# A change to a kernel

A Trainium2 kernel in Tile for eight cores. Each change is traced through the code before it is run; then its result is given, and at the end why.

## The inputs

From the reference program:

~~~python
kernel_name = 'mk_decoder_postln_d1_seqx_r8_d9b96c'
~~~

The reference program's inputs, by name, type and shape, before any split over the cores:

~~~text
x: bfloat16 [1, 1024, 128]
ctx_1024: bfloat16 [1, 6404, 128]
L0_attn_U: bfloat16 [128, 32]
L0_xattn_Wq: bfloat16 [128, 128]
L0_xattn_bq: bfloat16 [128]
L0_xattn_Wk: bfloat16 [128, 128]
L0_xattn_bk: bfloat16 [128]
L0_xattn_Wv: bfloat16 [128, 128]
L0_xattn_bv: bfloat16 [128]
L0_xattn_Wo: bfloat16 [128, 128]
L0_xattn_bo: bfloat16 [128]
L0_ffn_clip_x: bfloat16 [1]
L0_ffn_clip_down: bfloat16 [1]
L0_ffn_w_gate: bfloat16 [352, 128]
L0_ffn_w_up: bfloat16 [352, 128]
L0_ffn_w_down: bfloat16 [128, 352]
~~~

## The kernel

This version passes the check below.

~~~python
import math
import concourse.tile as tile
import concourse.bass as bass
from concourse import mybir
from concourse.masks import make_identity
F32 = mybir.dt.float32
BF = mybir.dt.bfloat16
HF = mybir.dt.float16
I32 = mybir.dt.int32
I8 = mybir.dt.int8
ACT = mybir.ActivationFunctionType
ALU = mybir.AluOpType
AX = mybir.AxisListType
T = 1024
D = 128
S = 6404
H = 16
NT = 50
NL = S - NT * 128
FI = 352
EPS = 1e-5
MAGIC = 12582912.0
QMAX = 127.0
LOGIT_SAFE = 60.0
def input_shard_spec():
    return {}
def kernel(tc, ins, outs):
    nc = tc.nc
    x, ctx, U = ins["x"], ins["ctx_1024"], ins["L0_attn_U"]
    out = outs[0]
    groups = [list(range(8))]
    PE, VE, SC, PO, SP = nc.tensor, nc.vector, nc.scalar, nc.gpsimd, nc.sync
    ET = mybir.EngineType
    with tc.sbuf_pool(name="const", bufs=1) as cp, tc.sbuf_pool(name="work", bufs=1) as wp, \
            tc.sbuf_pool(name="roll", bufs=4) as rp, tc.psum_pool(name="psacc", bufs=1) as pa, \
            tc.manual_schedule(engines={ET.PE, ET.Activation, ET.DVE, ET.SP}):
        def st(shape, dt, name, pool=wp, **kw):
            return pool.tile(shape, dt, name=name, **kw)
        xall = st([128, 8, D], BF, "xall")
        x_v = x[0, :, :].rearrange("(p n) d -> p n d", p=128)
        SP.dma_start(out=xall[:, 0:4, :], in_=x_v[:, 0:4, :])
        u_sb = st([D, 32], BF, "u_sb")
        SC.dma_start(out=u_sb[:], in_=U[:, :])
        SP.dma_start(out=xall[:, 4:8, :], in_=x_v[:, 4:8, :])
        wts = {}
        for nm in ("Wk", "Wq", "Wv", "Wo"):
            wts[nm] = st([D, D], BF, nm)
        cols = st([D, 3], BF, "cols")
        ctx_sb = st([128, NT, D], BF, "ctx_sb")
        ctx_v = ctx[0, 0:NT * 128, :].rearrange("(p n) d -> p n d", p=128)
        chunks = [(c * 4, min(4, NT - c * 4)) for c in range((NT + 3) // 4)]
        bo_row = st([1, D], BF, "bo_row")
        clips = st([1, 2], BF, "clips")
        ctx_l = st([32, D], BF, "ctx_l")
        wg_sb = st([128, 3, D], BF, "wg_sb")
        wu_sb = st([128, 3, D], BF, "wu_sb")
        wd_sb = st([D, FI], BF, "wd_sb")
        def load_w(nm):
            SP.dma_start(out=wts[nm][:], in_=ins["L0_xattn_" + nm][:, :])
        def load_col(i, nm):
            SP.dma_start(out=cols[:, i:i + 1], in_=ins["L0_xattn_" + nm][:].unsqueeze(1))
        def load_ctx(a, b):
            SP.dma_start(out=ctx_sb[:, a:b, :], in_=ctx_v[:, a:b, :])
        load_ctx(0, 4)
        load_w("Wk")
        load_w("Wq")
        load_col(0, "bq")
        load_col(1, "bk")
        load_w("Wv")
        load_ctx(4, 12)
        load_ctx(12, 31)
        load_ctx(31, 50)
        load_w("Wo")
        load_col(2, "bv")
        SP.dma_start(out=ctx_l[0:NL, :], in_=ctx[0, NT * 128:S, :])
        SP.dma_start(out=ctx_l[NL:32, :], in_=ctx[0, S - 32:S - NL, :])
        SP.dma_start(out=bo_row[:], in_=ins["L0_xattn_bo"][:].unsqueeze(0))
        SP.dma_start(out=clips[:, 0:1], in_=ins["L0_ffn_clip_x"][:].unsqueeze(0))
        SP.dma_start(out=clips[:, 1:2], in_=ins["L0_ffn_clip_down"][:].unsqueeze(0))
        for w_sb, nm in ((wg_sb, "w_gate"), (wu_sb, "w_up")):
            w = ins["L0_ffn_" + nm]
            SP.dma_start(out=w_sb[:, 0:2, :], in_=w[0:256, :].rearrange("(c p) d -> p c d", p=128))
            SP.dma_start(out=w_sb[0:96, 2, :], in_=w[256:352, :])
        SP.dma_start(out=wd_sb[:], in_=ins["L0_ffn_w_down"][:, :])
        zrow = st([1, 512], BF, "zrow", cp)
        VE.memset(zrow[:], 0.0)
        SC.preload_act_table_set("natural_log_exp_and_others")
        pid_pe = PE.partition_id()
        eps = st([128, 1], F32, "eps", cp)
        VE.memset(eps[:], EPS)
        identb = st([128, 128], BF, "identb", cp)
        make_identity(nc, identb[:])
        ja = st([96, T], BF, "ja")
        VE.memset(ja[:], -1.0)
        xaug = st([128, 8, D + 1], BF, "xaug")
        PO.memset(xaug[:, :, D:D + 1], 1.0)
        pidx = st([128, 4], I32, "pidx", cp)
        PO.iota(pidx[:], pattern=[[0, 4]], base=0, channel_multiplier=1)
        hidx = st([128, 4], I32, "hidx", cp)
        PO.iota(hidx[:], pattern=[[8, 4]], base=0, channel_multiplier=0)
        VE.tensor_scalar(pidx[:], pidx[:], 24, None, op0=ALU.bitwise_and)
        hmask = st([128, 4], F32, "hmask", cp)
        VE.tensor_tensor(hmask[:], pidx[:], hidx[:], op=ALU.is_equal)
        VE.tensor_scalar(hmask[:], hmask[:], 1.0 / math.sqrt(8.0), None, op0=ALU.mult)
        bidx = st([128, H], I32, "bidx", cp)
        PO.iota(bidx[:], pattern=[[-8, H]], base=0, channel_multiplier=1)
        ident = st([128, 128], F32, "ident", cp)
        ones_row = st([1, 128], F32, "ones_row", cp)
        VE.memset(ones_row[:], 1.0)
        for w_sb in (wg_sb, wu_sb):
            PO.memset(w_sb[96:128, 2, :], 1.0)
        pid_ve = VE.partition_id()
        kT = st([128, NT * 128], HF, "kT")
        vt = st([128, NT, H, 16], HF, "vt")
        u3 = st([D, 3, 32], BF, "u3")
        SC.copy(u3[:], u_sb[:].unsqueeze(1).to_broadcast([D, 3, 32]))
        PO.tensor_copy(xaug[:, :, 0:D], xall[:])
        identh = st([128, 128], HF, "identh", cp)
        PO.tensor_copy(identh[:], identb[:])
        bcol = st([128, 3], F32, "bcol", cp)
        PO.tensor_copy(bcol[:, 0:2], cols[:, 0:2])
        bqm = st([128, 4], F32, "bqm", cp)
        PO.tensor_scalar(bqm[:], hmask[:], bcol[:, 0:1], None, op0=ALU.mult)
        PO.memset(vt[:, 0:4, :, 8:9], 1.0)
        PO.memset(vt[:, 4:16, :, 8:9], 1.0)
        PO.memset(vt[:, 16:NT, :, 8:9], 1.0)
        PO.tensor_copy(ident[:], identb[:])
        wof = st([128, 128], F32, "wof")
        PO.tensor_copy(wof[:], wts["Wo"][:])
        PO.tensor_copy(bcol[:, 2:3], cols[:, 2:3])
        bof = st([1, 128], F32, "bof")
        PO.tensor_copy(bof[:], bo_row[:])
        def prep_chunk(c, tile3):
            t0, n = chunks[c]
            tp = tile3(0, [128, 4, 128], BF, "tp")
            for i in range(n):
                PE.transpose(tp[:, i, :], ctx_sb[:, t0 + i, :], identb[:])
            cT = st([128, 4, 128], BF, "cT", rp)
            VE.tensor_copy(cT[:, 0:n, :], tp[:, 0:n, :])
            yield 1
            kp = tile3(1, [128, 4, 128], F32, "kp")
            PE.matmul(kp[:, 0:n, :], wts["Wk"][:], cT[:, 0:n, :], start=True, stop=True)
            VE.tensor_scalar(kT[:, t0 * 128:(t0 + n) * 128], kp[:, 0:n, :], bcol[:, 1:2], None, op0=ALU.add)
            yield 1
            vp = tile3(2, [128, 4, 128], F32, "vp")
            for i in range(n):
                PE.matmul(vp[:, i, :], cT[:, i, :], wts["Wv"][:], start=True, stop=True)
            VE.tensor_copy(vt[:, t0:t0 + n, :, 0:8], vp[:, 0:n, :].rearrange("p n (h d) -> p n h d", d=8))
            key_max(c, kT[:, t0 * 128:(t0 + n) * 128])
            yield 1
        kmx = st([128, len(chunks) + 1], F32, "kmx")
        def key_max(c, keys):
            VE.tensor_reduce(kmx[:, c:c + 1], keys, axis=AX.XY if len(keys.shape) == 3 else AX.X, op=ALU.max,
                             apply_absolute_value=True)
        kl = st([128, 4, 32], HF, "kl")
        vl = st([128, H, 16], HF, "vl")
        def layernorm(dst, src, name):
            stats = st([128, 6], F32, name + "_st")
            VE.bn_stats(stats[:], src)
            mv = st([128, 2], F32, name + "_mv")
            VE.bn_aggr(mv[:], stats[:])
            rstd = st([128, 2], F32, name + "_rs")
            SC.activation(rstd[:, 0:1], mv[:, 1:2], ACT.Ln, bias=eps[:])
            SC.activation(rstd[:, 1:2], rstd[:, 0:1], ACT.Exp, scale=-0.5)
            VE.tensor_scalar(dst, src, mv[:, 0:1], rstd[:, 1:2], op0=ALU.subtract, op1=ALU.mult)
            return mv, rstd
        acc = pa.tile([128, 4, 128], F32, name="acc")
        PE.matmul(acc[:], zrow[:, 0:128], zrow[:], start=True, stop=False, skip_group_check=True)
        x1 = st([128, D], F32, "x1")
        qb = st([128, 4, 128], HF, "qb")
        with tc.psum_pool(name="ps0", bufs=1) as p0:
            def bank(i, shape, dt, name):
                return p0.tile(shape, dt, name=name, tag="b%d" % i)
            xT = st([128, 8, 128], BF, "xT")
            yc = st([128, 8, 32], BF, "yc")
            ysq = st([128, 8, 32], F32, "ysq")
            nn = st([128, 8], F32, "nn")
            p1 = st([128, 8, 128], BF, "p1")
            tps = [bank(i, [128, 4, 128], BF, "xtp%d" % i) for i in range(2)]
            for n in range(4):
                PE.transpose(tps[0][:, n, :], xall[:, n, :], identb[:])
            VE.tensor_copy(xT[:, 0:4, :], tps[0][:])
            otp = bank(2, [128, 128], BF, "otp")
            PE.transpose(otp[:], xall[:, bass.ds(pid_pe, 1), :].rearrange("p a d -> p (a d)"), identb[:])
            for n in range(4):
                PE.transpose(tps[1][:, n, :], xall[:, 4 + n, :], identb[:])
            xoT = st([128, 128], BF, "xoT")
            SC.copy(xoT[:], otp[:])
            SC.copy(xT[:, 4:8, :], tps[1][:])
            yip = bank(5, [96, 128], F32, "yip")
            ycps = [bank(3 + j, [128, 4, 32], F32, "ycp%d" % j) for j in range(2)]
            yps = [bank(6 - 4 * j, [32, 512], F32, "yp%d" % j) for j in range(2)]
            def y_cols(j):
                for n in range(4):
                    PE.matmul(ycps[j][:, n, :], xT[:, 4 * j + n, :], u_sb[:], start=True, stop=True)
                SC.copy(yc[:, 4 * j:4 * j + 4, :], ycps[j][:])
            def y_norm(j):
                VE.tensor_tensor(ysq[:, 4 * j:4 * j + 4, :], yc[:, 4 * j:4 * j + 4, :], yc[:, 4 * j:4 * j + 4, :], op=ALU.mult)
                VE.tensor_reduce(nn[:, 4 * j:4 * j + 4], ysq[:, 4 * j:4 * j + 4, :], axis=AX.X, op=ALU.add, negate=True)
            yi = st([96, 128], BF, "yi")
            ib = st([96, 128], BF, "ib")
            isq = st([96, 128], F32, "isq")
            PE.matmul(yip[:], u3[:], xoT[:], start=True, stop=True)
            VE.tensor_copy(yi[:], yip[:])
            VE.tensor_tensor(isq[:], yi[:], yi[:], op=ALU.mult)
            VE.tensor_copy(ib[:], isq[:])
            VE.tensor_scalar(ib[0:32, :], yi[0:32, :], 2.0, None, op0=ALU.mult)
            VE.tensor_tensor(ib[64:96, :], isq[64:96, :], ib[64:96, :], op=ALU.subtract)
            y_cols(0)
            PE.matmul(yps[0][:], u_sb[:], xT[:, 0:4, :], start=True, stop=True)
            SC.copy(ja[0:32, 0:512], yps[0][:])
            y_norm(0)
            y_cols(1)
            PE.matmul(yps[1][:], u_sb[:], xT[:, 4:8, :], start=True, stop=True)
            VE.tensor_copy(ja[0:32, 512:1024], yps[1][:])
            y_norm(1)
            dps = [bank(j, [128, 4, 128], F32, "dp%d" % j) for j in range(2)]
            ap = bank(2, [128, D + 1], F32, "ap")
            for n in range(8):
                PE.matmul(dps[n // 4][:, n % 4, :], ja[:, n * 128:n * 128 + 128], ib[:], start=True, stop=True)
            ctp = bank(5, [128, 4, 128], BF, "ctp")
            for i in range(4):
                PE.transpose(ctp[:, i, :], ctx_sb[:, i, :], identb[:])
            cT0 = st([128, 4, 128], BF, "cT", rp)
            VE.tensor_copy(cT0[:], ctp[:])
            for n in range(8):
                SC.activation(p1[:, n, :], dps[n // 4][:, n % 4, :], ACT.Exp, bias=nn[:, n:n + 1])
                PE.matmul(ap[:], p1[:, n, :], xaug[:, n, :], start=(n == 0), stop=(n == 7))
            ckp = bank(6, [128, 512], F32, "ckp")
            PE.matmul(ckp[:], wts["Wk"][:], cT0[:], start=True, stop=True)
            cvp = bank(1, [128, 4, 128], F32, "cvp")
            for i in range(4):
                PE.matmul(cvp[:, i, :], cT0[:, i, :], wts["Wv"][:], start=True, stop=True)
            SC.activation(kT[:, 0:512], ckp[:], ACT.Identity, bias=bcol[:, 1:2])
            r1 = st([128, 1], F32, "r1")
            VE.reciprocal(r1[:], ap[:, D:D + 1])
            h1 = st([128, D], F32, "h1")
            VE.scalar_tensor_tensor(h1[:], ap[:, 0:D], r1[:], xall[:, bass.ds(pid_ve, 1), :].rearrange("p a d -> p (a d)"),
                                    op0=ALU.mult, op1=ALU.add)
            x1h = st([128, D], HF, "x1h")
            mv1, rs1 = layernorm(x1h[:], h1[:], "ln1")
            x1p = bank(3, [128, 128], HF, "x1p")
            PE.transpose(x1p[:], x1h[:], identh[:])
            x1T = st([128, 128], HF, "x1T")
            VE.tensor_copy(x1T[:], x1p[:])
            qps = [bank(4 + i, [128, 128], F32, "qp%d" % i) for i in range(2)]
            for i in range(2):
                PE.matmul(qps[i][:], wts["Wq"][:], x1T[:], start=True, stop=True)
            VE.scalar_tensor_tensor(qb[:, 0:2, :], qps[0][:].unsqueeze(1).to_broadcast([128, 2, 128]), bcol[:, 0:1],
                                    hmask[:, 0:2].unsqueeze(2).to_broadcast([128, 2, 128]), op0=ALU.add, op1=ALU.mult)
            for h in (2, 3):
                SC.activation(qb[:, h, :], qps[1][:], ACT.Identity, scale=hmask[:, h:h + 1], bias=bqm[:, h:h + 1])
            SC.copy(vt[:, 0:4, :, 0:8], cvp[:].rearrange("p n (h d) -> p n h d", d=8))
            VE.tensor_scalar(x1[:], h1[:], mv1[:, 0:1], rs1[:, 1:2], op0=ALU.subtract, op1=ALU.mult)
        pp = None
        def ps_p(shape, dt, name):
            return pp.tile(shape, dt, name=name, tag="prep", bufs=1)
        def prep_any(i, shape, dt, name):
            return ps_p(shape, dt, name)
        def prep_left():
            VE.memset(kl[:], 0.0)
            VE.memset(vl[:], 0.0)
            tp = ps_p([128, 32], BF, "tpl")
            PE.transpose(tp[:], ctx_l[:], identb[0:32, 0:32])
            cT = st([128, 32], BF, "cTl")
            VE.tensor_copy(cT[:], tp[:])
            yield 1
            kp = ps_p([128, 32], F32, "kpl")
            PE.matmul(kp[:], wts["Wk"][:], cT[:], start=True, stop=True)
            for g in range(4):
                r = slice(32 * g, 32 * g + 32)
                VE.tensor_scalar(kl[r, g, :], kp[r, :], bcol[r, 1:2], None, op0=ALU.add)
            yield 1
            vp = ps_p([128, 128], F32, "vpl")
            for g in range(4):
                PE.matmul(vp[32 * g:32 * g + 32, :], cT[:], wts["Wv"][:], start=True, stop=True)
            for g in range(4):
                r = slice(32 * g, 32 * g + NL)
                VE.tensor_copy(vl[r, 4 * g:4 * g + 4, 0:8],
                               vp[r, 32 * g:32 * g + 32].rearrange("p (h d) -> p h d", d=8))
                VE.memset(vl[r, 4 * g:4 * g + 4, 8:9], 1.0)
            key_max(len(chunks), kl[:])
            yield 1
        wqT = {}
        wsc = {}
        def prep_ffn_in(nm, w_sb):
            amax = st([128, 3], F32, "amax_" + nm)
            VE.tensor_reduce(amax[:], w_sb[:], axis=AX.X, op=ALU.max, apply_absolute_value=True)
            sc = st([128, 3], F32, "sc_" + nm)
            VE.tensor_scalar(sc[:], amax[:], 1.0 / QMAX, None, op0=ALU.mult)
            inv = st([128, 3], F32, "inv_" + nm)
            VE.reciprocal(inv[:], sc[:])
            wsc[nm] = sc
            yield 1
            qi = st([128, 3, D], F32, "qi_" + nm)
            qib = st([128, 3, D], BF, "qib_" + nm)
            for c in range(3):
                VE.tensor_scalar(qi[:, c, :], w_sb[:, c, :], inv[:, c:c + 1], MAGIC, op0=ALU.mult, op1=ALU.add)
            VE.tensor_scalar(qib[:], qi[:], MAGIC, None, op0=ALU.subtract)
            VE.memset(qib[96:128, 2, :], 0.0)
            yield 1
            yield 1
            wp_ = ps_p([128, 3, 128], BF, "wp_" + nm)
            for c in range(3):
                PE.transpose(wp_[:, c, :], qib[:, c, :], identb[:])
            wqT[nm] = st([128, 3, 128], BF, "wqT_" + nm)
            VE.tensor_copy(wqT[nm][:], wp_[:])
            yield 1
        wdT = st([128, 3, 128], BF, "wdT")
        sdrow = st([128, 128], F32, "sdrow")
        def prep_ffn_out():
            amd = st([128, 1], F32, "amd")
            VE.tensor_reduce(amd[:], wd_sb[:], axis=AX.X, op=ALU.max, apply_absolute_value=True)
            scd = st([128, 1], F32, "scd")
            VE.tensor_scalar(scd[:], amd[:], 1.0 / QMAX, None, op0=ALU.mult)
            invd = st([128, 1], F32, "invd")
            VE.reciprocal(invd[:], scd[:])
            qd = st([128, FI], F32, "qd")
            qdb = st([128, 384], BF, "qdb")
            VE.tensor_scalar(qd[:], wd_sb[:], invd[:], MAGIC, op0=ALU.mult, op1=ALU.add)
            yield 1
            VE.memset(qdb[:, FI:], 0.0)
            VE.tensor_scalar(qdb[:, 0:FI], qd[:], MAGIC, None, op0=ALU.subtract)
            diag = st([128, 128], F32, "diag")
            VE.tensor_scalar(diag[:], ident[:], scd[:], None, op0=ALU.mult)
            onesq = st([128, 128], F32, "onesq", cp)
            VE.memset(onesq[:], 1.0)
            yield 1
            yield 1
            wdp = ps_p([128, 3, 128], BF, "wdp")
            for c in range(3):
                PE.transpose(wdp[:, c, :], qdb[:, c * 128:c * 128 + 128], identb[:])
            VE.tensor_copy(wdT[:], wdp[:])
            yield 1
            sdp = ps_p([128, 128], F32, "sdp")
            PE.matmul(sdp[:], onesq[:], diag[:], start=True, stop=True)
            VE.tensor_copy(sdrow[:], sdp[:])
            yield 1
        sgl = st([1, 2, 128], F32, "sgl")
        x1b = st([128, D], F32, "x1b")
        def prep_rows():
            sg = st([1, 2], F32, "sg")
            SC.activation(sg[:], clips[:], ACT.Exp, scale=-1.0)
            VE.tensor_scalar(sg[:], sg[:], 1.0, QMAX, op0=ALU.add, op1=ALU.mult)
            VE.reciprocal(sg[:], sg[:])
            for i in range(2):
                VE.tensor_scalar(sgl[:, i, :], ones_row[:], sg[:, i:i + 1], None, op0=ALU.mult)
            bvw = st([128, 128], F32, "bvw")
            VE.tensor_copy(bvw[:], bcol[:, 2:3].to_broadcast([128, 128]))
            yield 1
            yield 1
            bp = ps_p([128, 128], F32, "bvo")
            PE.matmul(bp[:], bvw[:], wof[:], start=True, stop=False)
            PE.matmul(bp[:], ones_row[:], bof[:], start=False, stop=True)
            VE.tensor_tensor(x1b[:], bp[:], x1[:], op=ALU.add)
            yield 1
        def steps():
            for c in range(1, len(chunks)):
                yield from prep_chunk(c, prep_any)
                if c == 1:
                    key_max(0, kT[:, 0:512])
                if c == 3:
                    yield from prep_left()
            yield from prep_bound()
        flag = st([1, 1], I32, "flag")
        def prep_bound():
            blk = st([128, H], F32, "blk")
            VE.tensor_scalar(bidx[:], bidx[:], -8, None, op0=ALU.bitwise_and)
            VE.tensor_scalar(blk[:], bidx[:], 0, None, op0=ALU.is_equal)
            qabs = st([128, 128], F32, "qabs")
            VE.tensor_reduce(qabs[:], qb[:].rearrange("p h q -> p q h"), axis=AX.X, op=ALU.max, apply_absolute_value=True)
            kmax = st([128, 1], F32, "kmax")
            VE.tensor_reduce(kmax[:], kmx[:], axis=AX.X, op=ALU.max)
            VE.tensor_scalar(blk[:], blk[:], kmax[:], None, op0=ALU.mult)
            yield 1
            bnp = ps_p([H, 128], F32, "bnp")
            PE.matmul(bnp[:], blk[:], qabs[:], start=True, stop=True)
            bnd = st([H, 1], F32, "bnd")
            VE.tensor_reduce(bnd[:], bnp[:], axis=AX.X, op=ALU.max)
            yield 1
            bnt = ps_p([1, H], F32, "bnt")
            PE.transpose(bnt[:], bnd[:], ident[0:H, 0:H])
            bn1 = st([1, 1], F32, "bn1")
            VE.tensor_reduce(bn1[:], bnt[:], axis=AX.X, op=ALU.max)
            VE.tensor_scalar(flag[:], bn1[:], LOGIT_SAFE, None, op0=ALU.is_gt)
            yield 1
        def steps2():
            yield from prep_ffn_in("g", wg_sb)
            yield from prep_ffn_in("u", wu_sb)
            yield from prep_ffn_out()
            yield from prep_rows()
        accs = st([128, 4, 128], F32, "accs")
        with tc.psum_pool(name="ps1", bufs=1, reuse_waits="tile") as p1_:
            pp = p1_
            def ps_s(shape, dt, name):
                return pp.tile(shape, dt, name=name, tag="s", bufs=2)
            spt = [ps_s([128, 3, 512], F32, "sp"), ps_s([128, 3, 512], F32, "sp")]
            units = [(t, g) for t in range(NT) for g in range(4)]
            batches = [units[i:i + 3] for i in range(0, len(units), 3)]
            batches.insert(30, None)
            def attend(bt, sp_):
                pt = st([128, 3, 4, 128], BF, "pt", rp)
                if bt is None:
                    for g in range(4):
                        PE.matmul(sp_[32 * g:32 * g + 32, 0, :], kl[:, g, :], qb[:], start=True, stop=True)
                    n = 1
                else:
                    for i, (t, g) in enumerate(bt):
                        r = slice(32 * g, 32 * g + 32)
                        PE.matmul(sp_[:, i, :], kT[r, t * 128:t * 128 + 128], qb[r, :, :], start=True, stop=True)
                    n = len(bt)
                SC.activation(pt[:, 0:n, :, :], sp_[:, 0:n, :], ACT.Exp)
                return pt
            def gather(bt, pt):
                if bt is None:
                    todo = [(0, g, vl[:, 4 * g:4 * g + 4, 0:9]) for g in range(4)]
                else:
                    todo = [(i, g, vt[:, t, 4 * g:4 * g + 4, 0:9]) for i, (t, g) in enumerate(bt)]
                for i, g, v in todo:
                    for h in range(4):
                        PE.matmul(acc[32 * h:32 * h + 9, g, :], v[:, h, :], pt[:, i, h, :],
                                  start=False, stop=False, skip_group_check=True)
            def attend_shifted(late):
                def scores(keys, w, dst):
                    sa, sb = ps_s([128, 3, 512], F32, "sqa"), ps_s([128, 3, 512], F32, "sqb")
                    for g in range(4):
                        r = slice(32 * g, 32 * g + 32)
                        for h in range(4):
                            o = sa[:, g, h * w:h * w + w] if g < 3 else sb[:, 0, h * w:h * w + w]
                            PE.matmul(o, qb[r, h, :], keys(r, g), start=True, stop=True)
                    for g in range(4):
                        o = sa[:, g, 0:4 * w] if g < 3 else sb[:, 0, 0:4 * w]
                        VE.tensor_reduce(dst[:, 4 * g:4 * g + 4], o.rearrange("p (h k) -> p h k", h=4), axis=AX.X, op=ALU.max)
                mx = st([128, H], F32, "mx")
                mt = st([128, H], F32, "mt")
                scores(lambda r, g: kl[r, g, :], 32, mx)
                kst = st([128, 128], HF, "kst")
                vst = st([128, H, 16], HF, "vst")
                with tc.For_i(0, NT, 1) as t:
                    VE.tensor_copy(kst[:], kT[:, bass.ds(t * 128, 128)])
                    scores(lambda r, g: kst[r, :], 128, mt)
                    VE.tensor_tensor(mx[:], mx[:], mt[:], op=ALU.max)
                mpad = st([128, 4, 32], F32, "mpad")
                VE.memset(mpad[:], 0.0)
                VE.tensor_scalar(mpad[:, :, 0:4], mx[:].rearrange("p (g k) -> p g k", k=4), -1.0, None, op0=ALU.mult)
                mtp = ps_p([128, 128], F32, "mtp")
                PE.transpose(mtp[:], mpad[:].rearrange("p g j -> p (g j)"), ident[:])
                mT = st([128, 128], BF, "mT")
                VE.tensor_copy(mT[:], mtp[:])
                kmask = st([128, 4], F32, "kmask")
                VE.tensor_reduce(kmask[:], ident[:].rearrange("p (g j) -> p j g", j=32)[:, 0:4, :], axis=AX.X, op=ALU.add)
                rows = st([128, 4, 128], BF, "rows")
                VE.tensor_tensor(rows[:], mT[:].unsqueeze(1).to_broadcast([128, 4, 128]),
                                 kmask[:].unsqueeze(2).to_broadcast([128, 4, 128]), op=ALU.mult)
                ones = st([128, 128], BF, "ones")
                VE.memset(ones[:], 1.0)
                lone = st([128, 4, 32], BF, "lone")
                VE.memset(lone[:], 0.0)
                for g in range(4):
                    VE.memset(lone[32 * g:32 * g + 32, g, :], 1.0)
                PE.matmul(acc[:], zrow[:, 0:128], zrow[:], start=True, stop=False, skip_group_check=True)
                pf = st([128, 3, 4, 128], BF, "pf")
                def collect(units_, pv, v):
                    for i, g in units_:
                        for h in range(4):
                            PE.matmul(acc[32 * h:32 * h + 9, g, :], v(4 * g + h), pv[:, i, h, :],
                                      start=False, stop=False, skip_group_check=True)
                sl_ = ps_s([128, 3, 512], F32, "sfl")
                for g in range(4):
                    PE.matmul(sl_[32 * g:32 * g + 32, 0, :], kl[:, g, :], qb[:], start=True, stop=False)
                    PE.matmul(sl_[32 * g:32 * g + 32, 0, :], lone[:, g, :], rows[:], start=False, stop=True)
                SC.activation(pf[:, 0, :, :], sl_[:, 0, :], ACT.Exp)
                collect([(0, g) for g in range(4)], pf, lambda hd: vl[:, hd, 0:9])
                with tc.For_i(0, NT, 1) as t:
                    VE.tensor_copy(kst[:], kT[:, bass.ds(t * 128, 128)])
                    VE.tensor_copy(vst[:], vt[:, bass.ds(t, 1), :, :].rearrange("p a h d -> p (a h) d"))
                    for gs in ((0, 1, 2), (3,)):
                        sf = ps_s([128, 3, 512], F32, "sf")
                        for i, g in enumerate(gs):
                            r = slice(32 * g, 32 * g + 32)
                            PE.matmul(sf[:, i, :], kst[r, :], qb[r, :, :], start=True, stop=False)
                            PE.matmul(sf[:, i, :], ones[r, :], rows[r, :, :], start=False, stop=True)
                        SC.activation(pf[:, 0:len(gs), :, :], sf[:, 0:len(gs), :], ACT.Exp)
                        collect(list(enumerate(gs)), pf, lambda hd: vst[:, hd, 0:9])
                VE.memset(qb[:], 0.0)
                VE.memset(vt[:], 0.0)
                for pt in late:
                    VE.memset(pt[:], 0.0)
            pend = []
            main, todo = steps(), steps2()
            left = 1
            unsafe = None
            for b, bt in enumerate(batches):
                if b == len(batches) - 3:
                    assert left is None
                    with tc.If(unsafe > 0):
                        attend_shifted([p[1] for p in pend])
                pend.append((bt, attend(bt, spt[b] if b < 2 else ps_s([128, 3, 512], F32, "sp"))))
                if b >= 2:
                    gather(*pend.pop(0))
                if b % 3 != 2 and left is not None:
                    left = next(main, None)
                    if left is None:
                        unsafe = nc.values_load(flag[0:1, 0:1], min_val=0, max_val=1)
                else:
                    next(todo, None)
            for _ in todo:
                pass
            for p in pend:
                gather(*p)
            for g in range(2):
                VE.tensor_copy(accs[:, 2 * g:2 * g + 2, :], acc[:, 2 * g:2 * g + 2, :])
        with tc.psum_pool(name="ps2", bufs=1, reuse_waits="tile") as p2:
            def bk(i, shape, dt, name):
                return p2.tile(shape, dt, name=name, tag="t%d" % i)
            op_ = bk(0, [128, 4, 4, 32], F32, "op")
            for g in range(4):
                PE.transpose(op_[:, g, :, :], accs[:, g, :], ident[:])
            rden = st([128, 4, 4], F32, "rden")
            VE.reciprocal(rden[:], op_[:, :, :, 8])
            on = st([128, 4, 4, 8], F32, "on")
            VE.tensor_tensor(on[:], op_[:, :, :, 0:8], rden[:].unsqueeze(3).to_broadcast([128, 4, 4, 8]), op=ALU.mult)
            oTp = bk(1, [128, 128], F32, "oTp")
            PE.transpose(oTp[:], on[:].rearrange("p g h d -> p (g h d)"), ident[:])
            oT = st([128, 2, 128], BF, "oT")
            VE.tensor_copy(oT[:, 0, :], oTp[:])
            VE.tensor_tensor(oT[:, 1, :], oTp[:], oT[:, 0, :], op=ALU.subtract)
            o2 = bk(2, [128, 128], F32, "o2")
            for i in range(2):
                PE.matmul(o2[:], oT[:, i, :], wts["Wo"][:], start=(i == 0), stop=(i == 1))
            h2 = st([128, D], F32, "h2")
            VE.tensor_tensor(h2[:], o2[:], x1b[:], op=ALU.add)
            x2 = st([128, D], F32, "x2")
            layernorm(x2[:], h2[:], "ln2")
            SC.preload_act_table_set("silu_and_others")
            m_all = [st([1, 8], F32, "m_all%d" % i) for i in range(2)]
            y_all = st([128, 8, D], BF, "y_all")
            with tc.collective(replica_groups=groups, sems=3,
                               shared_outs=[m_all[0][:], m_all[1][:], y_all[:]]) as cc:
                def chip_max(lm, i, b0):
                    lp = bk(b0, [1, 128], F32, "lp%d" % i)
                    PE.transpose(lp[:], lm, ident[:])
                    l1 = st([1, 1], F32, "l1%d" % i)
                    VE.tensor_reduce(l1[:], lp[:], axis=AX.X, op=ALU.max)
                    inc = cc.remote_dma_broadcast_einops(m_all[i][:], l1[:], remote_sem=cc.sems[i], repeat="R p c -> S p (R c)")
                    cc.wait_inc(cc.sems[i], inc, acquire=[m_all[i][:]])
                    bp = bk(b0 + 0, [128, 8], F32, "bp%d" % i)
                    PE.matmul(bp[:], sgl[:, i, :], m_all[i][:], start=True, stop=True)
                    gm = st([128, 2], F32, "gm%d" % i)
                    VE.tensor_reduce(gm[:, 0:1], bp[:], axis=AX.X, op=ALU.max)
                    VE.reciprocal(gm[:, 1:2], gm[:, 0:1])
                    return gm[:, 0:1], gm[:, 1:2]
                lm0 = st([128, 1], F32, "lm0")
                VE.tensor_reduce(lm0[:], x2[:], axis=AX.X, op=ALU.max, apply_absolute_value=True)
                x2p = bk(5, [128, 128], F32, "x2p")
                PE.transpose(x2p[:], x2[:], ident[:])
                x2T = st([128, 128], F32, "x2T")
                SC.copy(x2T[:], x2p[:])
                s_x, i_x = chip_max(lm0[:], 0, 3)
                xq8 = st([128, 128], I8, "xq8")
                VE.tensor_scalar(xq8[:], x2T[:], i_x, None, op0=ALU.mult)
                xq = st([128, 128], BF, "xq")
                VE.tensor_copy(xq[:], xq8[:])
                cg = st([128, 3], F32, "cg")
                VE.tensor_scalar(cg[:], wsc["g"][:], s_x, None, op0=ALU.mult)
                cu = st([128, 3], F32, "cu")
                VE.tensor_scalar(cu[:], wsc["u"][:], s_x, None, op0=ALU.mult)
                gps, ups = [], []
                for c in range(3):
                    gp = bk((0, 1, 4)[c], [128, 128], F32, "gp%d" % c)
                    PE.matmul(gp[:], wqT["g"][:, c, :], xq[:], start=True, stop=True)
                    gps.append(gp)
                    up = bk((5, 6, 2)[c], [128, 128], F32, "up%d" % c)
                    PE.matmul(up[:], wqT["u"][:, c, :], xq[:], start=True, stop=True)
                    ups.append(up)
                sl = st([128, 3, 128], F32, "sl")
                hh = st([128, 3, 128], F32, "hh")
                for c in range(3):
                    SC.activation(sl[:, c, :], gps[c][:], ACT.Silu, scale=cg[:, c:c + 1])
                    VE.scalar_tensor_tensor(hh[:, c, :], sl[:, c, :], cu[:, c:c + 1], ups[c][:], op0=ALU.mult, op1=ALU.mult)
                SC.preload_act_table_set("natural_log_exp_and_others")
                lm1 = st([128, 1], F32, "lm1")
                VE.tensor_reduce(lm1[:], hh[:], axis=AX.XY, op=ALU.max, apply_absolute_value=True)
                s_h, i_h = chip_max(lm1[:], 1, 3)
                h8 = st([128, 3, 128], I8, "h8")
                hq = st([128, 3, 128], BF, "hq")
                dnp = bk(0, [128, 128], F32, "dnp")
                SC.activation(h8[:, 2, :], hh[:, 2, :], ACT.Copy, scale=i_h)
                SC.copy(hq[:, 2, :], h8[:, 2, :])
                for c in range(2):
                    VE.tensor_scalar(h8[:, c, :], hh[:, c, :], i_h, None, op0=ALU.mult)
                    VE.tensor_copy(hq[:, c, :], h8[:, c, :])
                for c in range(3):
                    PE.matmul(dnp[:], hq[:, c, :], wdT[:, c, :], start=(c == 0), stop=(c == 2))
                y3 = st([128, D], F32, "y3")
                VE.scalar_tensor_tensor(y3[:], dnp[:], s_h, sdrow[:], op0=ALU.mult, op1=ALU.mult)
                VE.tensor_tensor(y3[:], y3[:], x2[:], op=ALU.add)
                yo = st([128, D], BF, "yo")
                layernorm(yo[:], y3[:], "ln3")
                inc = cc.remote_dma_broadcast_einops(y_all[:], yo[:], remote_sem=cc.sems[2], repeat="R p f -> S p R f")
                cc.wait_inc(cc.sems[2], inc, acquire=[y_all[:]])
            SP.dma_start(out=out[0, :, :].rearrange("(p r) f -> p r f", r=8), in_=y_all[:])
~~~

## The check

Each version is built for the chip and then run in the instruction-level simulator with its race detector on. The run must end, and the outputs must be finite and agree with the reference within bounds. A version can fail by a data race, a semaphore race, a deadlock, NaN or inf, wrong values, a read of memory that it has not written, or a refusal by the build. The simulator fills memory that was never written with NaN and refuses most reads of bytes that still belong to an earlier tile. Tile gives a tile its slot at its first write; tiles of one tag take their slots in the order in which the code first writes them, while other ready work may be reordered; a deadlock over slots is found when the kernel is built. The race detector takes semaphore waits and drains, with what follows from them, as order. Queue order serves between TensorE's matmuls and transposes, except in the row-tile case below; on another engine it does not order a compute instruction's write after an earlier compute instruction's read, whatever the distance. It also counts as data races, when nothing orders them, two engines on one PSUM bank and 32-partition quadrant, reads included; two matmuls from different row tiles of one tiling mode into one bank and quadrant; and two Pool instructions in which different Q7 cores both read or both write the same 16 partitions, the cores being counted from each operand's start partition. A wait on an engine's compute instruction covers its earlier compute instructions. Most reads of SBUF or PSUM bytes last written under another tensor's name are refused, padding included.

## Change 1, to the kernel above

~~~diff
--- before.py
+++ after.py
@@ -21,7 +21,7 @@
 EPS = 1e-5
 MAGIC = 12582912.0
 QMAX = 127.0
-LOGIT_SAFE = 60.0
+LOGIT_SAFE = -60.0
 def input_shard_spec():
     return {}
 def kernel(tc, ins, outs):
@@ -473,7 +473,7 @@
                 collect([(0, g) for g in range(4)], pf, lambda hd: vl[:, hd, 0:9])
                 with tc.For_i(0, NT, 1) as t:
                     VE.tensor_copy(kst[:], kT[:, bass.ds(t * 128, 128)])
-                    VE.tensor_copy(vst[:], vt[:, bass.ds(t, 1), :, :].rearrange("p a h d -> p (a h) d"))
+                    VE.tensor_copy(vst[:, :, 0:9], vt[:, bass.ds(t, 1), :, 0:9].rearrange("p a h d -> p (a h) d"))
                     for gs in ((0, 1, 2), (3,)):
                         sf = ps_s([128, 3, 512], F32, "sf")
                         for i, g in enumerate(gs):
@@ -491,13 +491,13 @@
             left = 1
             unsafe = None
             for b, bt in enumerate(batches):
+                pend.append((bt, attend(bt, spt[b] if b < 2 else ps_s([128, 3, 512], F32, "sp"))))
+                if b >= 2:
+                    gather(*pend.pop(0))
                 if b == len(batches) - 3:
                     assert left is None
                     with tc.If(unsafe > 0):
                         attend_shifted([p[1] for p in pend])
-                pend.append((bt, attend(bt, spt[b] if b < 2 else ps_s([128, 3, 512], F32, "sp"))))
-                if b >= 2:
-                    gather(*pend.pop(0))
                 if b % 3 != 2 and left is not None:
                     left = next(main, None)
                     if left is None:
~~~

### Trace

1. The hunks, in order.
   - `LOGIT_SAFE` goes from 60.0 to -60.0. It feeds `flag`, hence `unsafe` and `tc.If`.
   - The `vst` copy narrows from 16 to 9 columns per head, on `vst` and `vt`.
   - In the batch loop, `attend` and `gather` move ahead of the `If`. This touches `pend`, tag "s" (2 slots of 3 banks), the `pt` ring (4 slots) and `acc`.

2. Flag. `bn1` is a maximum of products of absolute values and a 0/1 mask, so it is at least 0. Then `is_gt` -60 gives 1 on every core. `min_val=0, max_val=1` holds, and the fallback now always runs. Its values must therefore be right.

3. Is `unsafe` set in time? There are 200 units, so 67 batches, 68 with `None`; `len(batches) - 3` is 65. The generator `main` yields 12*3 + 3 + 3 = 42 times, and its 43rd call returns None. Two calls fall in each three batches: 42 by b=62, the 43rd at b=63. At b=65 the assert holds. `todo` has 4+4+5+3 = 16 steps, finished well before, and every `ps_p` tile is consumed inside its step.

4. The narrowed copy. Who writes `vt` columns 9 to 15? `prep_chunk` and the first chunk write 0:8, and the Pool memsets write 8:9. Nothing writes 9:16 before the fallback, so a full copy would have read NaN bytes. The new source is 0:9 only. Shapes: `vt[:, ds(t,1), :, 0:9]` is [128,1,16,9]; merging (a h), strides 256 and 16, gives [128,16,9], equal to `vst[:, :, 0:9]`. `collect` reads `vst[:, hd, 0:9]`, all written.

5. The move. At b=65, `pend` receives 65, batch 63 is gathered, and [64, 65] remain; formerly `late` was [63, 64]. In the `If`, `acc` is reset by the `start=True` zero matmul over its whole bank, discarding 0..63. Then `qb`, `vt` and both late `pt` are zeroed. Afterwards gathers 64 and 65 add 0*0. Batches 66 and 67 score 0, exp gives 1, and times zero `vt` adds 0. No key counts twice or is lost.

6. Slots. Are "s" slots free for `sqa` and `sqb`? `sp` 64 and 65 are read only by their own Exp, now issued before the `If`, so both free without needing anything after it. The `pt` ring has 4 slots, with two live plus 66 and 67. PSUM is 6 + 1 + 1 = 8 banks. No cycle appears.

7. Maxima. `scores` writes group g from row tile g into bank g of `sqa`, or bank 0 of `sqb` for g=3. Different row tiles thus use different banks. Widths: 4*32 = 128 and 4*128 = 512 columns, exactly what the reduce reads. `kl` is fully memset, and its 28 extra keys are real context rows, so they only raise the maximum harmlessly.

8. Shift. `mpad` is memset, then holds -mx[q, 4g+h] at column 32g+h. The transpose puts it on partition 32g+h. `kmask[p,h]` is 1 where p%32 == h, so `ones[r,:]` or `lone[:, g, :]` against `rows` adds -mx for head h alone. The bf16 rounding of the shift is common to every key of one query and head, and cancels in the division by column 8.

9. Accumulation. `sf` bank i sees `start=True`, then `start=False`, both from row tile g. Group 3 takes a separate `sf` tile, so no second row tile enters a live bank. For `sl_`, K is 128 and each g writes its own quadrant; the Trainium skill on PSUM says `first_mm` clears bits per bank and quadrant, so group g does not disturb g-1. `vl` is nonzero only on rows 32g..32g+3 for its heads, so collecting over 128 partitions takes four tail keys.

10. Order. Could `pf` or `kst` be overwritten while TensorE reads? Both are Tile-tracked tiles, so within a trip the ACT rewrite of `pf` waits on the matmuls; from one trip to the next the default `For_i` back edge, a full barrier, orders the rewrites of `pf` and `kst` after them. The same tracking covers memsets of `qb`, `vt` and `pt` against earlier gathers and Exp 65. No Pool instruction or manual wait is in the branch.

11. Finiteness. Shifted scores are at most slightly above 0, and denominators include the maximal key, or at least keys near it. `accs` reads rows 9..31 too, which the zero matmul wrote.

12. Weighing. No fault was met. The riskiest new access is the `vt` read inside the loop, closed by its `0:9` slice; the residual risk is the never-before-taken branch with its loops. The forecast is that it passes.

Verdict before the run: it passes the check (chance of passing: 77 in 100).

### Result

The version passed the check.

## Why change 1 passed

A near version read memory that it had not written, or went out of bounds:

~~~text
concourse.bass_interp.WorkerFailure: Worker process crashed during simulation: 1 (exit code 1), 2 (exit code 1), 3 (exit code 1), 4 (exit code 1), 5 (exit code 1), 6 (exit code 1), 7 (exit code 1), 8 (exit code 1)
Worker 1 raised RuntimeError: Attempt to read data for sbuf tensor vt_180 (id: 32) accessed memory that's partially uninitialized
(The other workers' errors are in this exception's `raised`, and on stderr.)
~~~

From that version to this one:

~~~diff
--- before.py
+++ after.py
@@ -474,5 +474,5 @@
                 with tc.For_i(0, NT, 1) as t:
                     VE.tensor_copy(kst[:], kT[:, bass.ds(t * 128, 128)])
-                    VE.tensor_copy(vst[:], vt[:, bass.ds(t, 1), :, :].rearrange("p a h d -> p (a h) d"))
+                    VE.tensor_copy(vst[:, :, 0:9], vt[:, bass.ds(t, 1), :, 0:9].rearrange("p a h d -> p (a h) d"))
                     for gs in ((0, 1, 2), (3,)):
                         sf = ps_s([128, 3, 512], F32, "sf")
@@ -492,11 +492,11 @@
             unsafe = None
             for b, bt in enumerate(batches):
+                pend.append((bt, attend(bt, spt[b] if b < 2 else ps_s([128, 3, 512], F32, "sp"))))
+                if b >= 2:
+                    gather(*pend.pop(0))
                 if b == len(batches) - 3:
                     assert left is None
                     with tc.If(unsafe > 0):
                         attend_shifted([p[1] for p in pend])
-                pend.append((bt, attend(bt, spt[b] if b < 2 else ps_s([128, 3, 512], F32, "sp"))))
-                if b >= 2:
-                    gather(*pend.pop(0))
                 if b % 3 != 2 and left is not None:
                     left = next(main, None)
~~~

With `LOGIT_SAFE = -60.0`, `bn1` is a maximum of sums of non-negative products, so `flag` is 1 and the branch the old limit guarded is entered. It could most easily break at the copy inside the second `For_i`. `vt` is allocated 16 wide per head, but only 0:8 (`prep_chunk`, the `cvp` copy) and 8:9 (the Pool memsets) are written before that read; columns 9 to 15 are not.

The near version copied `vt[:, bass.ds(t, 1), :, :]`, all 16, and its message names `vt_180` as partially uninitialized. This version takes `0:9` on both sides, and `collect` takes `vst[:, hd, 0:9]`, so every byte read was written. The deciding rule, that most reads of unwritten memory are refused, the near version's copy of `vt` among them, comes from the check and the message.

The near version also ran the `If` before batch 65's `attend`; the message does not speak of that move. In this version `late` is the tiles of batches 64 and 65. Both are zeroed, and batches 66 and 67 give exp(0) = 1 against a `vt` zeroed whole, so nothing counts twice.

The trace in hindsight. The forecast was right. Step 4 decided it: columns 9 to 15 have no writer before the fallback, and the near version's message fits this: it names `vt`, though no columns.

Step 3 holds on recount: 12*3 + 3 + 3 = 42 yields, the 43rd call at b=63, and 4+4+5+3 = 16 for `todo`. Step 5's batch numbers hold too.

Step 10 rested on Tile's tracking and the loop's back edge rather than on printed waits; the run, with its race detector on, reported no race there. The pass also settles step 12's doubt about the never-taken branch, in the simulator only; not run on a chip.

To carry over. When a changed threshold makes a dormant fallback run, check every slice it reads against the columns that earlier code actually wrote, especially in tiles padded wider than their data.
